# A change to a kernel

A Trainium2 kernel in Tile for eight cores. Each change is traced through the code before it is run; then its result is given, and at the end why.

## The inputs

From the reference program:

~~~python
kernel_name = 'mk_adj_resnorm_d2_adj_r2_4d058d'
~~~

The reference program's inputs, by name, type and shape, before any split over the cores:

~~~text
x: bfloat16 [3327, 256]
adj: bfloat16 [3327, 3327]
L0_gnn_Wks: bfloat16 [8, 256, 64]
L0_gnn_Wqs: bfloat16 [8, 256, 64]
L0_gnn_Wvs: bfloat16 [8, 256, 64]
L0_gnn_Wo: bfloat16 [8, 64, 256]
L1_gnn_W_sa: bfloat16 [256, 256]
L1_gnn_a_sa: bfloat16 [1, 512]
L1_gnn_W_gcnb: bfloat16 [256, 256]
L1_gnn_b_gcnb: bfloat16 [256]
L1_gnn_Wa: bfloat16 [1, 512]
L1_gnn_ba: bfloat16 [1]
L1_gnn_Wb: bfloat16 [1, 512]
L1_gnn_bb: bfloat16 [1]
~~~

## The kernel

This version passes the check below. Parts that the changes do not touch are left out, as marked.

~~~python
import concourse.bass as bass
from concourse import mybir
F32 = mybir.dt.float32
BF = mybir.dt.bfloat16
ACTF = mybir.ActivationFunctionType
ALU = mybir.AluOpType
RG = [list(range(8))]
N = 3327
D = 256
Q = 416
NT = 26
EYE = 1.0078125
EB = 22
LO, HI = 1e-20, 1e30
FE = mybir.ALL_ENGINES
QB = [(0, 128), (128, 128), (256, 128), (384, 32)]
def input_shard_spec():
    return {}
def kernel(tc, ins, outs):
    nc = tc.nc
    x, adj, out = ins["x"], ins["adj"], outs[0]
    Wq, Wk, Wv, Wo = (ins["L0_gnn_W" + s] for s in ("qs", "ks", "vs", "o"))
# ... lines 23 to 25 left out
    with pool as sb, psp as ps, epool as ep:
# ... lines 27 to 30 left out
        xq = sb.tile([128, 3, D], BF, name="xq")
        xq3 = sb.tile([32, D], BF, name="xq3")
        wq = sb.tile([128, 2, 8, 64], BF, name="wq")
        wk = sb.tile([128, 2, 8, 64], BF, name="wk")
        wv = sb.tile([128, 2, 8, 64], BF, name="wv")
        wo = sb.tile([128, 4, D + 8], BF, name="wo")
        xl = sb.tile([128, 2, D], BF, name="xl")
        arow = [(sb, ep)[k // 2].tile([104, 3328], BF, tag=("z", "u")[k // 2], bufs=2, name=f"arow{k}") for k in range(4)]
        arow3 = sb.tile([32, 3328], BF, tag="t3", name="arowl")
        blk = sb.tile([128, 3, 128], BF, name="blk")
        last = (pid * 2911 + 6) // 7 + 415
        def load_w(eng, w, src, h0, h1):
            for c in range(2):
                eng.dma_start(out=w[:, c, h0:h1], in_=src[h0:h1, c * 128:(c + 1) * 128, :].rearrange("h p k -> p h k"))
# ... lines 45 to 52 left out
        def load_adj(k):
            n = 103 if k == 3 else 104
            nc.sync.dma_start(out=arow[k][0:n, 0:N], in_=adj[bass.ds(pid * Q + 104 * k, n), :])
        load_adj(0)
        load_adj(1)
        ident = sb.tile([128, 128], BF, name="ident")
        eyec = sb.tile([128, 128], BF, name="eyec")
        ones = sb.tile([128, 128], BF, name="ones")
        identf = sb.tile([128, 128], F32, name="identf")
        epst = sb.tile([128, 1], F32, name="epst")
        s_all = sb.tile([128, 3, 4, 2], F32, name="s_all")
# ... lines 64 to 73 left out
        mhalf = sb.tile([128, 1], F32, name="mhalf")
        nc.vector.memset(mhalf[:], -0.5)
        warm = sb.tile([128, 1], BF, name="warm")
# ... lines 77 to 79 left out
        sel = sb.tile([128, 2], F32, name="sel")
        sel4 = sb.tile([128, 1], F32, name="sel4")
# ... lines 82 to 84 left out
        def spsum(dt=F32, n=512, name="s"):
            return ps.tile([128, 2, n], dt, tag="s", bufs=3, name=name)
        flip = [0]
        def bank(dt=F32, name="bk"):
            flip[0] ^= 1
            return ps.tile([128, 512 if dt == F32 else 1024], dt, tag=("o", "sm")[flip[0]], bufs=1, name=name)
        def cp(eng, dst, src):
            (eng.copy if eng is nc.scalar else eng.tensor_copy)(dst, src)
# ... lines 93 to 95 left out
        xqT = sb.tile([128, 2, Q], BF, name="xqT")
        xlT = sb.tile([128, 2, D], BF, name="xlT")
# ... lines 98 to 103 left out
        qTs = sb.tile([128, 4, Q], BF, name="qT")
        qT = [qTs[:, p] for p in range(4)]
        kvs = [sb.tile([128, 768], BF, name=f"kvs{p}") for p in range(4)]
        kvs0 = kvs[0]
        kv = sb.tile([128, 4, 8, 768], BF, name="kv")
        kvg = [kv[:, p] for p in range(4)]
        kl = sb.tile([128, 4, D], BF, name="kl")
        vl = sb.tile([128, 4, D], BF, name="vl")
        def proj(dst, w, p, src, n, eng):
            t = bank()
            for c in range(2):
                nc.tensor.matmul(t[:, 0:n], lhsT=w[:, c, 2 * p:2 * p + 2, :].rearrange("p h k -> p (h k)"), rhs=src[:, c, 0:n], start=(c == 0), stop=(c == 1))
            cp(eng, dst, t[:, 0:n])
# ... lines 117 to 125 left out
        def bc(i, dst, src, pat="R p f -> S p R f"):
            incs.append((i, cc.remote_dma_broadcast_einops(dst, src, remote_sem=cc.sems[i], repeat=pat), dst))
# ... lines 128 to 140 left out
        wsa = sb.tile([128, 2, D], BF, name="wsa")
        wgb = sb.tile([128, 2, 258], BF, name="wgb")
        asab = sb.tile([128, 2, D], BF, name="asab")
        w8 = sb.tile([128, 2, 8], BF, name="w8")
        w4, w4l = w8[:, :, 0:4], w8[:, :, 4:8]
        brow = sb.tile([1, 258], BF, name="brow")
# ... lines 147 to 153 left out
        nc.sync.dma_start(out=asab[:].rearrange("p a b -> p (a b)"), in_=ins["L1_gnn_a_sa"][0:1, :].to_broadcast([128, 512]))
        nc.sync.dma_start(out=brow[:, 0:256], in_=ins["L1_gnn_b_gcnb"][:].rearrange("(a b) -> a b", a=1))
        nc.sync.dma_start(out=brow[:, 256:257], in_=ins["L1_gnn_ba"][:].rearrange("(a b) -> a b", a=1))
        nc.sync.dma_start(out=brow[:, 257:258], in_=ins["L1_gnn_bb"][:].rearrange("(a b) -> a b", a=1))
        blk3 = sb.tile([32, 128], BF, name="blk3")
        svT = sb.tile([128, 4, 128], BF, name="svT")
        aT = sb.tile([128, NT, Q], BF, name="aT")
        al = sb.tile([104, 4, 2, 128], BF, name="al")
        def eye(k, eng):
            own = arow[k][:, bass.ds(pidv * Q + 104 * k, 104)]
            nc.vector.tensor_tensor(out=own, in0=own, in1=eyec[0:104, 0:104], op=ALU.max)
            eng.tensor_copy(al[:, k].rearrange("p j (r c) -> p (j r) c", c=32), arow[k][:].rearrange("p (r c) -> p r c", c=Q)[:, :, 384:416])
        def transpose_adj(k, engs, gs=(0, 1, 2)):
            for g in gs:
                pt = bank(BF, "pa")
                ts = list(range(9 * g, min(9 * g + 9, NT)))
                for i, t in enumerate(ts):
                    c0 = (t // 3) * Q + (t % 3) * 128
                    src = arow[k][:, c0:c0 + 128] if t < 24 else al[:, k, t - 24, :]
                    nc.tensor.transpose(pt[:, 104 * i:104 * i + 104], src, ident[0:104, 0:104])
                cp(engs[g], aT[:, ts[0]:ts[-1] + 1, 104 * k:104 * k + 104], pt[:, 0:104 * len(ts)].rearrange("p (a b) -> p a b", b=104))
        ats = sb.tile([128, 4, Q], BF, name="at")
        at = [ats[:, p] for p in range(4)]
        def kT(p, t):
            if t < 24:
                return kvg[p][:, t // 3, (t % 3) * 128:(t % 3) * 128 + 128]
            return kl[:, p, (t - 24) * 128:(t - 24) * 128 + 128]
        def vt(p, t):
            if t < 24:
                return kvg[p][:, t // 3, 384 + (t % 3) * 128:512 + (t % 3) * 128]
            return vl[:, p, (t - 24) * 128:(t - 24) * 128 + 128]
        acc = {}
        es = {}
        def qk(p, t):
            s = spsum(name="sc")
            for h in range(2):
                r = slice(64 * h, 64 * h + 64)
                nc.tensor.matmul(s[:, h, 0:Q], lhsT=kT(p, t)[r, :], rhs=qT[p][r, :], start=True, stop=True)
            e = es[p, t] = ep.tile([128, 2, Q], BF, tag="e", bufs=EB, name="e")
            nc.scalar.activation(e[:], s[:, :, 0:Q], ACTF.Exp, scale=0.125)
        def mask(p, t):
            e = es[p, t]
            nc.vector.tensor_tensor(out=e[:], in0=e[:], in1=aT[:, t:t + 1, :].to_broadcast([128, 2, Q]), op=ALU.mult)
        def av(p, t):
            if t == 0:
                acc[p] = (ps.tile([128, 512], F32, tag="o", bufs=1, name="o"), ps.tile([128, 512], F32, tag="sm", bufs=1, name="sm"))
            v = vt(p, t)
            for h in range(2):
                r = slice(64 * h, 64 * h + 64)
                nc.tensor.matmul(acc[p][0][r, 0:Q], lhsT=v[:, r], rhs=es[p, t][:, h, :], start=(t == 0), stop=(t == NT - 1))
            if t == NT - 1:
                oS = nrm[p] = [ep.tile([128, Q], F32, tag="oS", bufs=1, name="oS")]
                nc.vector.tensor_copy(oS[0][:], acc[p][0][:, 0:Q])
        def sums(p, t):
            for h in range(2):
                g = 32 * h + 64 * (t % 2)
                nc.tensor.matmul(acc[p][1][g:g + 32, 0:Q], lhsT=ones[:, 0:32], rhs=es[p, t][:, h, :], start=(t < 2), stop=(t >= NT - 2), tile_position=(0, g))
            if t == NT - 1:
                smS = ep.tile([128, Q], F32, tag="smS", bufs=1, name="smS")
                nrm[p].append(smS)
                if p < 3:
                    nc.vector.tensor_copy(smS[:], acc[p][1][:, 0:Q])
                else:
                    nc.scalar.copy(smS[:, 0:256], acc[p][1][:, 0:256])
                    nc.vector.tensor_copy(smS[:, 256:Q], acc[p][1][:, 256:Q])
        nrm = {}
        def norm_b(p):
            smS = nrm[p][1]
            st = spsum(name="st")[:, 0, 0:8]
            for b, (q0, n) in enumerate(QB):
                nc.tensor.matmul(st[0:n, 2 * b:2 * b + 2], lhsT=smS[:, q0:q0 + n], rhs=sel[:], start=True, stop=True)
            def post():
                sa = s_all[:, p].rearrange("p a b -> p (a b)")
                nc.vector.tensor_copy(sa[:, 0:6], st[:, 0:6])
                nc.vector.tensor_copy(sa[0:32, 6:8], st[0:32, 6:8])
                rr = ep.tile([128, 8], F32, tag="rr", bufs=2, name="rr")
                nc.vector.reciprocal(rr[:], sa)
                rp = ep.tile([128, 8, 64], F32, tag="rp", bufs=1, name="rp")
                nrm[p].append(rp)
                nc.vector.tensor_copy(rp[:], rr[:].unsqueeze(2).to_broadcast([128, 8, 64]))
            return post if p == 2 else post()
        def norm_c(p):
            oS, smS, rp = nrm[p]
            st = spsum(name="st")
            for b, (q0, n) in enumerate(QB):
                nc.tensor.transpose(st[:, 0, q0:q0 + n], rp[0:n, 2 * b:2 * b + 2, :].rearrange("p a b -> p (a b)"), identf[0:n, 0:n])
            def post():
                nc.vector.tensor_tensor(out=at[p], in0=oS[:], in1=st[:, 0, 0:Q], op=ALU.mult)
            return post if p == 2 else post()
        eye(0, nc.gpsimd)
        transpose_adj(0, (nc.scalar, nc.vector, nc.scalar))
        proj(qT[0], wq, 0, xqT, Q, nc.vector)
        eye(1, nc.gpsimd)
        transpose_adj(1, (nc.vector, nc.scalar, nc.vector))
        for i, inc, dst in incs:
            cc.wait_inc(cc.sems[i], inc, acquire=[dst])
        def xl_t():
            pt = bank(BF)
            for c in range(2):
                for j in range(2):
                    nc.tensor.transpose(pt[:, 256 * c + 128 * j:256 * c + 128 * j + 128], xl[:, j, 128 * c:128 * c + 128], ident[:])
            nc.vector.tensor_copy(xlT[:].rearrange("p a b -> p (a b)"), pt[:, 0:512])
        def mm(out, lhsT, rhs):
            for c in range(2):
                nc.tensor.matmul(out, lhsT=lhsT(c), rhs=rhs(c), start=(c == 0), stop=(c == 1))
        def w2(w, p):
            return lambda c: w[:, c, 2 * p:2 * p + 2, :].rearrange("p h k -> p (h k)")
        def kv_proj(p):
            t = spsum()
            mm(t[:, 0, 0:384], w2(wk, p), lambda c: xqT[:, c, 0:384])
            for b in range(3):
                mm(t[:, 1, 128 * b:128 * b + 128], lambda c: xqT[:, c, 128 * b:128 * b + 128], w2(wv, p))
            nc.vector.tensor_copy(kvs[p][:].rearrange("p (a b) -> p a b", b=384), t[:, :, 0:384])
        def ql_proj(p):
            t = spsum()
            if p:
                mm(t[:, 0, 0:Q], w2(wq, p), lambda c: xqT[:, c, :])
            mm(t[:, 1, 0:256], w2(wk, p), lambda c: xlT[:, c, :])
            for j in range(2):
                mm(t[:, 1, 256 + 128 * j:384 + 128 * j], lambda c: xlT[:, c, 128 * j:128 * j + 128], w2(wv, p))
            if p:
                nc.vector.tensor_copy(qT[p], t[:, 0, 0:Q])
            nc.vector.tensor_copy(kl[:, p, :], t[:, 1, 0:256])
            nc.vector.tensor_copy(vl[:, p, :], t[:, 1, 256:512])
        def eye_t(k, g):
            if g == 0:
                eye(k, nc.gpsimd)
            transpose_adj(k, (nc.vector,) * 3, (g,))
        def send(p):
            bc(p + 1, kvg[p], kvs[p][:])
            i, inc, dst = incs[-1]
            cc.wait_inc(cc.sems[i], inc, acquire=[dst])
        tiles = [(p, t) for p in range(4) for t in range(NT)]
        fill = {0: [xl_t], 2: [lambda: ql_proj(0)],
                7: [lambda: eye_t(2, 0)], 8: [lambda: eye_t(2, 1)], 9: [lambda: eye_t(2, 2)],
# ... lines 289 to 293 left out
        srg = sb.tile([128, 8, 3], F32, name="srg")
        srd = nc.dram_tensor("srd", [256, 1], F32)
        x1d = nc.dram_tensor("x1d", [256, D], BF)
        ex = {}
        def open_x1():
            ex["x1g"] = [ep.tile([128, 8, D], BF, tag="u", bufs=2, name=f"x1g{b}") for b in range(2)] + [sb.tile([128, 8, D], BF, tag="t3", name="x1g2")]
            ex["cm"] = tc.collective(replica_groups=RG, shared_outs=[srg[:], *(g[:] for g in ex["x1g"]), srd[:, :], x1d[:, :]], sems=6)
            ex["cc"] = ex["cm"].__enter__()
        def bcx(i, dst, src, pat="R p f -> S p R f"):
            c = ex["cc"]
            inc = c.remote_dma_broadcast_einops(dst, src, remote_sem=c.sems[i], repeat=pat)
            c.wait_inc(c.sems[i], inc, acquire=[dst])
        masked = [0]
        def masks(hi):
            for i in range(masked[0], min(hi, len(tiles))):
                mask(*tiles[i])
            masked[0] = hi
        wlr = sb.tile([128, 2, 2], F32, name="wlr")
        junk = sb.tile([128, D], F32, name="junk")
        wlf = sb.tile([128, 2, 2], F32, name="wlf")
        wsum = sb.tile([128, 4], F32, name="wsum")
        wof = sb.tile([128, 4, 4], F32, name="wof")
        def small():
            a3 = arow3[:].rearrange("p (r c) -> p r c", c=Q)
            nc.vector.tensor_copy(blk3[:].rearrange("p (r c) -> p r c", c=32), a3[:, bass.ds(pidv // 4 * 4, 4), 384:416])
            g = nc.gpsimd
            for c in range(2):
                for i in range(2):
                    g.tensor_tensor(out=junk[:], in0=wsa[:, c, :], in1=asab[:, i, :], op=ALU.mult)
                    n = D
                    while n > 1:
                        n //= 2
                        o = junk[:, 0:n] if n > 1 else wlr[:, c, i:i + 1]
                        g.tensor_tensor(out=o, in0=junk[:, 0:n], in1=junk[:, n:2 * n], op=ALU.add)
            g.tensor_copy(w4[:, :, 0:2], wlr[:])
            g.memset(w4l, 0.0)
            g.tensor_tensor(out=wlf[:], in0=wlr[:], in1=w4[:, :, 0:2], op=ALU.subtract)
            g.tensor_copy(w4l[:, :, 0:2], wlf[:])
        def small_w():
            pt = spsum(BF, 1024, "pw")
            for c in range(2):
                for p in range(4):
                    nc.tensor.transpose(pt[:, 0, 512 * c + 128 * p:512 * c + 128 * p + 128], wo[:, p, 128 * c:128 * c + 128], ident[:])
            woT = ep.tile([128, 8, 128], BF, tag="rp", bufs=1, name="woT")
            nc.vector.tensor_copy(woT[:].rearrange("p a b -> p (a b)"), pt[:, 0, :])
            return woT
        def small_x(woT):
            t = spsum(name="wx")
            for p in range(5):
                k = 0
                for c in range(2):
                    for w in (w4, w4l):
                        nc.tensor.matmul(t[:, 0, 4 * p:4 * p + 4], lhsT=(woT[:, 4 * c + p, :] if p < 4 else ones[:]), rhs=w[:, c, :], start=(k == 0), stop=(k == 3))
                        k += 1
            nc.vector.tensor_copy(wof[:].rearrange("p a b -> p (a b)"), t[:, 0, 0:16])
# ... lines 349 to 352 left out
        def small_t():
            pt = spsum(BF, 1024, "pa")
            for b in range(3):
                nc.tensor.transpose(pt[:, 0, 128 * b:128 * b + 128], blk[:, b, :], ident[:])
            nc.tensor.transpose(pt[:, 0, 384:416], blk3[:], ident[0:32, 0:32])
            nc.vector.tensor_copy(svT[:].rearrange("p a b -> p (a b)")[:, 0:Q], pt[:, 0, 0:Q])
        counts = [0, 0, 6, 6, 6, 8, 6, 6, 6, 4, 4, 6, 6, 6, 8, 6, 6]
        nxt = 0
        for j, n in enumerate(counts):
            group = tiles[nxt:nxt + n]
            nxt += n
            def scores(lo, hi):
                for i in range(lo, min(hi, len(tiles))):
                    qk(*tiles[i])
                    for f in fill.get(i, ()):
                        f()
# ... lines 369 to 382 left out
        def yp(b):
            return (ya, yb)[b // 2][0:QB[b][1], b % 2, 0:D]
        def y_mm(y, b, first, ps_):
            q0, n = QB[b]
            y = y[0:n, b % 2, 0:D + 8]
            for p in ps_:
                nc.tensor.matmul(y, lhsT=at[p][:, q0:q0 + n], rhs=wo[:, p, :], start=(p == 0), stop=(p == 3))
                if p == 0:
                    nc.tensor.matmul(y[:, 0:D], lhsT=ident[0:n, 0:n], rhs=(xq[:, b, :] if b < 3 else xq3[:]), start=False, stop=False)
                    for c in range(2):
                        nc.tensor.matmul(y[:, D:D + 8], lhsT=xqT[:, c, q0:q0 + n], rhs=w8[:, c, :], start=False, stop=False)
        ok = sb.tile([128, 33], F32, name="ok")
        okb = sb.tile([128, 1], BF, name="okb")
        bad = sb.tile([1, 1], mybir.dt.int32, name="bad")
        sv = s_all[:].rearrange("p a b c -> p (a b c)")
        nc.vector.tensor_scalar(out=ok[:, 0:24], in0=sv, scalar1=LO, scalar2=None, op0=ALU.is_ge)
        nc.vector.scalar_tensor_tensor(out=ok[:, 0:24], in0=sv, scalar=HI, in1=ok[:, 0:24], op0=ALU.is_le, op1=ALU.mult)
        nc.vector.tensor_reduce(out=ok[:, 32:33], in_=ok[:, 0:24], op=ALU.min, axis=mybir.AxisListType.X)
        qk(3, 24)
        qk(3, 25)
        masks(len(tiles))
        for g in (range(90, 98), range(98, 101), range(101, 104)):
            for i in g:
                av(*tiles[i])
            for i in g:
                sums(*tiles[i])
        mv = [sb.tile([128, 4, 2], F32, name=f"mv{i}") for i in range(2)]
        for m in mv:
            nc.vector.memset(m[:], 1.0)
        rs = [sb.tile([128, 4], F32, name=f"rs{i}") for i in range(2)]
        nm = [sb.tile([128, 4], F32, name="nm")]
        x1f = sb.tile([128, 4, D], F32, tag="z", bufs=2, name="x1f")
        x1b = sb.tile([128, 4, D], BF, name="x1b")
        x1l = sb.tile([128, 2, D], BF, name="x1l")
        srl = sb.tile([128, 2], F32, name="srl")
        sx = sb.tile([128, 4, 4], F32, name="sx")
        lr = ep.tile([128, 4, 128], F32, tag="rp2", bufs=1, name="lr")
        x1g = ex["x1g"]
        def ln_stats(k, b, z, n):
            st = ep.tile([128, 6], F32, tag="st", bufs=4, name="st")
            nc.vector.bn_stats(st[0:n, :], z)
            nc.vector.bn_aggr(mv[k][0:n, b, :], st[0:n, :])
        def rstd1(b, n):
            r = rs[1][0:n, b:b + 1]
            nc.vector.tensor_scalar_add(r, mv[1][0:n, b, 1:2], 1e-5)
            nc.gpsimd.tensor_tensor(out=r, in0=r, in1=mhalf[0:n, :], op=ALU.pow)
        def ln_apply(k, d, z, b, n, eng):
            if eng is nc.scalar:
                nc.scalar.activation(d, z, ACTF.Identity, scale=rs[k][0:n, b:b + 1], bias=nm[k][0:n, b:b + 1])
            else:
                eng.tensor_scalar(out=d, in0=z, scalar1=mv[k][0:n, b, 0:1], scalar2=rs[k][0:n, b:b + 1], op0=ALU.subtract, op1=ALU.mult)
        nc.scalar.activation(warm[:], epst[:], ACTF.Sqrt)
        oS, smS = nrm[3]
        st = ps.tile([128, 512], F32, tag="sm", bufs=1, name="st")
        QF = (0, 128, 256, 288)
        fp = spsum(name="fp")
        ya = spsum(name="ya")
        yb = spsum(name="yb")
        y_mm(ya, 0, True, range(3))
        for b, q0 in enumerate(QF):
            nc.tensor.matmul(st[:, Q + 2 * b:Q + 2 * b + 2], lhsT=smS[:, q0:q0 + 128], rhs=sel[:], start=True, stop=True)
        y_mm(ya, 1, True, range(3))
        y_mm(yb, 3, True, range(3))
        rr = ep.tile([128, 8], F32, tag="rr", bufs=2, name="rr")
        nc.vector.reciprocal(rr[:], st[:, Q:Q + 8])
        rp = ep.tile([128, 8, 64], F32, tag="rp", bufs=1, name="rp")
        nc.vector.tensor_copy(rp[:], rr[:].unsqueeze(2).to_broadcast([128, 8, 64]))
        nc.vector.tensor_scalar(out=ok[:, 24:32], in0=st[:, Q:Q + 8], scalar1=LO, scalar2=None, op0=ALU.is_ge)
        nc.vector.scalar_tensor_tensor(out=ok[:, 24:32], in0=st[:, Q:Q + 8], scalar=HI, in1=ok[:, 24:32], op0=ALU.is_le, op1=ALU.mult)
        nc.vector.tensor_reduce(out=okb[:], in_=ok[:, 24:33], op=ALU.min, axis=mybir.AxisListType.X)
        for b, q0 in enumerate(QF):
            nc.tensor.transpose(st[:, q0:q0 + 128], rp[:, 2 * b:2 * b + 2, :].rearrange("p a b -> p (a b)"), identf[:])
        y_mm(yb, 2, True, range(3))
        nc.tensor.matmul(fp[0:1, 0, 0:1], lhsT=okb[:], rhs=ones[:, 0:1], start=True, stop=True)
        def at3(b):
            q0, n = QB[b]
            nc.vector.tensor_tensor(out=at[3][:, q0:q0 + n], in0=oS[:, q0:q0 + n], in1=st[:, q0:q0 + n], op=ALU.mult)
        def stats0(b):
            n = QB[b][1]
            ln_stats(0, b, yp(b), n)
        def rstd0():
            r = rs[0][:]
            nc.scalar.activation(r, mv[0][:, :, 1], ACTF.Sqrt, bias=epst[:])
            t = ep.tile([128, 4, 4], F32, tag="st2", bufs=1, name="t")
            mu = mv[0][:, :, 0].unsqueeze(1).to_broadcast([128, 4, 4])
            nc.vector.tensor_tensor(out=t[:], in0=wsum[:].unsqueeze(2).to_broadcast([128, 4, 4]), in1=mu, op=ALU.mult)
            for k, op in ((0, ALU.subtract), (4, ALU.add)):
                lo = D + k
                nc.vector.tensor_tensor(out=t[:, :, 0:2], in0=ya[:, :, lo:lo + 4].rearrange("p b i -> p i b"), in1=t[:, :, 0:2], op=op)
                nc.vector.tensor_tensor(out=t[:, :, 2], in0=yb[:, 0, lo:lo + 4], in1=t[:, :, 2], op=op)
                nc.vector.tensor_tensor(out=t[0:32, :, 3], in0=yb[0:32, 1, lo:lo + 4], in1=t[0:32, :, 3], op=op)
            nc.vector.reciprocal(r, r)
            nc.vector.tensor_tensor(out=sx[:], in0=t[:], in1=r.unsqueeze(1).to_broadcast([128, 4, 4]), op=ALU.mult)
            nc.vector.scalar_tensor_tensor(out=nm[0][:], in0=mv[0][:, :, 0], scalar=-1.0, in1=r, op0=ALU.mult, op1=ALU.mult)
        def fallback():
            top = sb.tile([128, 2, Q], F32, tag="t2", name="top")[:]
            fb = sb.tile([128, 2, 2, Q], F32, tag="z", bufs=2, name="fb")
            sm, mb = fb[:, 0], fb[:, 1]
            bias = ep.tile([128, 1, Q], F32, tag="e", bufs=EB, name="bias")
            e = ep.tile([128, 2, Q], BF, tag="e", bufs=EB, name="fe")
            mx = ep.tile([128, 4], F32, tag="rr", bufs=2, name="mx")
            mxr = ep.tile([128, 4, 128], F32, tag="rp", bufs=1, name="mxr")
            tp, o, den = yb, acc[3][0], st
            qc = ep.tile([128, 1, Q], BF, tag="e", bufs=EB, name="qc")
            kc = ep.tile([128, 2, 128], BF, tag="e", bufs=EB, name="kc")
            def masked_scores(p, t):
                if isinstance(t, tuple):
                    r, b = t
                    src = kv[:, bass.ds(p, 1), bass.ds(r, 1), :].rearrange("p a r (c n) -> p (a r c) n", c=2)
                    nc.scalar.copy(kc[:], src[:, :, 128 * b:128 * b + 128])
                    a = aT[:, bass.ds(r * 3 + b, 1), :]
                else:
                    for i, w in enumerate((kl, vl)):
                        nc.scalar.copy(kc[:, i:i + 1, :], w[:, bass.ds(p, 1), 128 * (t - 24):128 * (t - 24) + 128])
                    a = aT[:, t:t + 1, :]
                for h in range(2):
                    r = slice(64 * h, 64 * h + 64)
                    nc.tensor.matmul(ya[:, h, 0:Q], lhsT=kc[r, 0, :], rhs=qc[r, 0, :], start=True, stop=True)
                nc.vector.tensor_scalar(out=bias[:], in0=a, scalar1=-1.0, scalar2=10.24, op0=ALU.add, op1=ALU.mult)
                nc.vector.scalar_tensor_tensor(out=bias[:], in0=bias[:], scalar=1e30, in1=bias[:], op0=ALU.mult, op1=ALU.min)
                nc.vector.tensor_tensor(out=sm, in0=ya[:, :, 0:Q], in1=bias[:].to_broadcast([128, 2, Q]), op=ALU.add)
            def largest(p, t):
                masked_scores(p, t)
                nc.vector.tensor_tensor(out=top, in0=top, in1=sm, op=ALU.max)
            def attend(p, t, first=False, last_=False):
                masked_scores(p, t)
                nc.vector.tensor_tensor(out=sm, in0=sm, in1=mb, op=ALU.subtract)
                nc.scalar.activation(e[:], sm, ACTF.Exp, scale=0.125)
                for h in range(2):
                    r = slice(64 * h, 64 * h + 64)
                    nc.tensor.matmul(o[r, 0:Q], lhsT=kc[:, 1, r], rhs=e[:, h, :], start=first, stop=last_)
                for h in range(2):
                    r = slice(64 * h, 64 * h + 64)
                    nc.tensor.matmul(den[r, 0:Q], lhsT=ones[:, 0:64], rhs=e[:, h, :], start=first, stop=last_)
            with tc.For_i(0, 4) as p:
                nc.vector.memset(top, -3e38)
# ... lines 519 to 524 left out
                for h in range(2):
                    for b, q0 in enumerate(QF):
                        nc.tensor.transpose(tp[:, 0, 128 * b:128 * b + 128], top[:, h, q0:q0 + 128], identf[:])
                    nc.vector.tensor_reduce(out=mx[:], in_=tp[:, 0, :].rearrange("p (a b) -> p a b", b=128), op=ALU.max, axis=mybir.AxisListType.X)
                    nc.vector.tensor_copy(mxr[:], mx[:].unsqueeze(2).to_broadcast([128, 4, 128]))
                    for b, q0 in enumerate(QF):
                        nc.tensor.transpose(tp[:, 1, q0:q0 + 128], mxr[:, b, :], identf[:])
                    nc.vector.tensor_copy(mb[:, h, :], tp[:, 1, 0:Q])
                attend(p, 24, first=True)
                with tc.For_i(0, 8) as r:
                    for b in range(3):
                        attend(p, (r, b))
                attend(p, 25, last_=True)
                nc.vector.reciprocal(top[:, 0, :], den[:, 0:Q])
                nc.vector.tensor_tensor(out=ats[:, bass.ds(p, 1), :], in0=o[:, 0:Q].unsqueeze(1), in1=top[:, 0:1, :], op=ALU.mult)
            for b in range(4):
                y_mm((ya, yb)[b // 2], b, True, range(4))
        for b in range(4):
            at3(b)
        y_mm(ya, 0, False, (3,))
        y_mm(ya, 1, False, (3,))
        y_mm(yb, 2, False, (3,))
        y_mm(yb, 3, False, (3,))
        nc.vector.tensor_scalar(out=bad[:], in0=fp[0:1, 0, 0:1], scalar1=127.5, scalar2=None, op0=ALU.is_lt)
        for b in range(4):
            stats0(b)
        rstd0()
        def keep_warm(k):
            for i in range(k):
                nc.tensor.matmul(fp[:, 1, 0:Q], lhsT=ones[:], rhs=xqT[:, 0, :], start=True, stop=True)
        keep_warm(6)
        flag = nc.values_load(bad[0:1, 0:1], engines=FE, skip_runtime_bounds_check_because="a comparison gives 0 or 1")
        with tc.If(flag != 0, preferred_fallthrough_block=False):
            fallback()
            for b in range(4):
                stats0(b)
            rstd0()
        def apply0(b, eng):
            n = QB[b][1]
            ln_apply(0, x1b[0:n, b, :], yp(b), b, n, eng)
        slp = ps.tile([128, 512], F32, tag="sm", bufs=1, name="slp")
        keep_warm(2)
        apply0(0, nc.scalar)
        nc.vector.tensor_copy(lr[:], sx[:, 0, :].unsqueeze(2).to_broadcast([128, 4, 128]))
        apply0(1, nc.vector)
        bcx(0, srg[:], sx[:, 1, 0:3])
        bcx(2, x1g[0][:], x1b[:, 0, :])
        bcx(1, srd[:, :], sx[0:32, 1, 3:4], "R p f -> S (R p) f")
        bcx(3, x1g[1][:], x1b[:, 1, :])
        apply0(2, nc.scalar)
        apply0(3, nc.vector)
        nc.scalar.activation(warm[:], epst[:], ACTF.Exp)
        bcx(4, x1g[2][:], x1b[:, 2, :])
        bcx(5, x1d[:, :], x1b[0:32, 3, :], "R p f -> S (R p) f")
        ex["cm"].__exit__(None, None, None)
        nc.sync.dma_start(out=srl[:], in_=srd[:, :].rearrange("(j p) f -> p (j f)", p=128))
        nc.sync.dma_start(out=x1l[:], in_=x1d[:, :].rearrange("(j p) f -> p j f", p=128))
        for b, (q0, n) in enumerate(QB):
            nc.tensor.transpose(slp[:, q0:q0 + n], lr[0:n, b, :], identf[0:n, 0:n])
        keep_warm(4)
# ... lines 585 to 587 left out
        def x1t(t):
            return x1g[t % 3][:, t // 3, :] if t < 24 else x1l[:, t - 24, :]
        order = [3 * r + b for b in range(3) for r in range(8)] + [24, 25]
        cl = sb.tile([128, 1, Q], BF, name="cl")
        nc.scalar.activation(cl[:, 0, :], slp[:, 0:Q], ACTF.Exp, scale=-0.01)
        def x1_res(b):
            n = QB[b][1]
            ln_apply(0, x1f[0:n, b, :], yp(b), b, n, nc.scalar)
        es = {}
        ets = []
        for g in range(NT // 2):
            a, b = order[2 * g:2 * g + 2]
            et = ep.tile([128, 2, Q], BF, tag="e", bufs=EB, name="et")
            es[a], es[b] = et[:, 0, :], et[:, 1, :]
            ets.append(et)
        POOL_E = (3, 5, 6, 8, 9, 11, 12)
        e1s = [ep.tile([128, 2, Q], BF, tag="e", bufs=EB, name="e1") for k in range(5)]
        def pre(g, eng):
            a, b = order[2 * g:2 * g + 2]
            eng.tensor_tensor(out=ets[g][:], in0=aT[:, a:b + 1:b - a, :], in1=cl[:].to_broadcast([128, 2, Q]), op=ALU.mult)
        for g in POOL_E:
            pre(g, nc.gpsimd)
        for g in range(3):
            pre(g, nc.vector)
        nsr = sb.tile([128, 26], F32, name="nsr")
        dsr = sb.tile([128, 26], F32, name="dsr")
        aA = spsum(name="aA")
        for i, t in enumerate(order):
            for c in range(2):
                nc.tensor.matmul(aA[:, c, 0:Q], lhsT=x1t(t)[:, 128 * c:128 * c + 128], rhs=aT[:, t, :], start=(i == 0), stop=(i == NT - 1))
        gA = sb.tile([128, 2, Q], BF, name="gA")
        gE = sb.tile([128, 2, Q], BF, name="gE")
        sES = sb.tile([128, Q], F32, name="sES")
        rden = sb.tile([128, 4], F32, name="rden")
        gate = sb.tile([128, 4, 2], F32, name="gate")
        t2 = sb.tile([128, 4, D], F32, tag="t2", name="t2")
        z2 = sb.tile([128, 4, D], F32, tag="z", bufs=2, name="z2")
        ob = sb.tile([128, 4, D], BF, name="ob")
        PARTS = [(0, 256, (0, 1)), (256, 160, (2, 3))]
        aE = {}
        sE = {}
        def att(part, tt):
            q0, n, _ = PARTS[part]
            if part not in aE:
                aE[part] = spsum(name="aE")
                sE[part] = ps.tile([128, 512], F32, tag=("o", "sm")[part], bufs=1, name="sE")
            for i in tt:
                t = order[i]
                for c in range(2):
                    nc.tensor.matmul(aE[part][:, c, 0:n], lhsT=x1t(t)[:, 128 * c:128 * c + 128], rhs=es[t][:, q0:q0 + n], start=(i == 0), stop=(i == NT - 1))
                if i % 4 == 3 or i == NT - 1:
                    for k in range(i - i % 4, i + 1):
                        q = 32 * (k % 4)
                        nc.tensor.matmul(sE[part][q:q + 32, 0:n], lhsT=ones[:, 0:32], rhs=es[order[k]][:, q0:q0 + n], start=(k < 4), stop=(k >= NT - 4), tile_position=(0, q))
        def conv(b):
            q0, n = QB[b]
            fb = spsum(name="fb")[0:n, 0, 0:258]
            for c in range(2):
                nc.tensor.matmul(fb, lhsT=gA[:, c, q0:q0 + n], rhs=wgb[:, c, :], start=(c == 0), stop=False)
            nc.tensor.matmul(fb, lhsT=ones[0:1, 0:n], rhs=brow[:], start=False, stop=True)
            g = gate[0:n, b, :]
            nc.vector.tensor_tensor(out=g, in0=fb[:, 256:258], in1=sx[0:n, 2:4, b], op=ALU.add)
            nc.scalar.activation(g, g, ACTF.Tanh, scale=0.5)
            nc.gpsimd.tensor_scalar(out=g, in0=g, scalar1=0.5, scalar2=0.5, op0=ALU.mult, op1=ALU.add)
            nc.scalar.activation(t2[0:n, b, :], fb[:, 0:D], ACTF.Copy, scale=gate[0:n, b, 1:2])
        def prep(part):
            q0, n, _ = PARTS[part]
            nc.scalar.copy(sES[:, q0:q0 + n], sE[part][:, 0:n])
            nc.vector.tensor_copy(gE[:, 0, q0:q0 + n], aE[part][:, 0, 0:n])
            nc.vector.tensor_copy(gE[:, 1, q0:q0 + n], aE[part][:, 1, 0:n])
        fa = {}
        def mix(b):
            q0, n = QB[b]
            f = fa[b] = spsum(name="fa")
            nc.tensor.matmul(f[0:n, 1, 0:1], lhsT=sES[:, q0:q0 + n], rhs=sel4[:], start=True, stop=True)
            for c in range(2):
                nc.tensor.matmul(f[0:n, 0, 0:D], lhsT=gE[:, c, q0:q0 + n], rhs=wsa[:, c, :], start=(c == 0), stop=(c == 1))
        def out1(b):
            n = QB[b][1]
            f = fa[b]
            rd = rden[0:n, b:b + 1]
            nc.vector.tensor_scalar_add(rd, f[0:n, 1, 0:1], 1e-5)
            nc.vector.reciprocal(rd, rd)
            nc.vector.tensor_tensor(out=rd, in0=rd, in1=gate[0:n, b, 0:1], op=ALU.mult)
            z = z2[0:n, b, :]
            nc.vector.scalar_tensor_tensor(out=z, in0=f[0:n, 0, 0:D], scalar=rd, in1=t2[0:n, b, :], op0=ALU.mult, op1=ALU.add)
            nc.scalar.activation(z, z, ACTF.Tanh, scale=0.5)
        def out2(b):
            n = QB[b][1]
            z = z2[0:n, b, :]
            nc.vector.scalar_tensor_tensor(out=z, in0=z, scalar=0.5, in1=x1f[0:n, b, :], op0=ALU.mult, op1=ALU.add)
            ln_stats(1, b, z, n)
        def out3(b):
            n = QB[b][1]
            rstd1(b, n)
            ln_apply(1, ob[0:n, b, :], z2[0:n, b, :], b, n, nc.vector)
        og = kv[:, 1].rearrange("p r (b d) -> p r b d", b=3)
        od = nc.dram_tensor("od", [256, D], BF)
        def send_out(b):
            c = occ
            dst, src, pat = (og[:, :, b, :], ob[:, b, :], "R p f -> S p R f") if b < 3 else (od[:, :], ob[0:32, 3, :], "R p f -> S (R p) f")
            inc = c.remote_dma_broadcast_einops(dst, src, remote_sem=c.sems[b], repeat=pat)
            c.wait_inc(c.sems[b], inc, acquire=[dst])
        def store(b):
            if b < 3:
                r7 = out[7 * Q + 128 * b:7 * Q + 128 * b + 128, :]
                nc.sync.dma_start(out=out[0:7 * Q, :].rearrange("(r q) d -> r q d", q=Q)[:, 128 * b:128 * b + 128, :].rearrange("r q d -> q r d"), in_=og[:, 0:7, b, :])
                nc.sync.dma_start(out=r7, in_=og[:, 7, b, :])
            else:
                nc.scalar.dma_start(out=out[0:7 * Q, :].rearrange("(r q) d -> r q d", q=Q)[:, 384:416, :], in_=od[0:224, :].rearrange("(r q) d -> r q d", q=32))
                nc.scalar.dma_start(out=out[7 * Q + 384:N, :], in_=od[224:255, :])
        nc.scalar.activation(nsr[:, 0:24], srg[:].rearrange("p r b -> p (r b)"), ACTF.Copy, scale=-1.0)
        nc.scalar.activation(dsr[:, 0:24], srg[:].rearrange("p r b -> p (r b)"), ACTF.Exp, scale=-0.01)
        with tc.collective(replica_groups=RG, shared_outs=[og, od[:, :]], sems=4) as occ:
            for i, t in enumerate(order):
                if i == 22:
                    nc.scalar.activation(nsr[:, 24:26], srl[:], ACTF.Copy, scale=-1.0)
                    nc.scalar.activation(dsr[:, 24:26], srl[:], ACTF.Exp, scale=-0.01)
                if i % 2 == 0:
                    e1t = e1s[i // 2 % 5]
                nc.scalar.activation(e1t[:, i % 2, :], slp[:, 0:Q], ACTF.Exp, bias=nsr[:, t:t + 1], scale=-1.0)
                nc.vector.tensor_scalar(out=es[t], in0=es[t], scalar1=dsr[:, t:t + 1], scalar2=None, op0=ALU.mult)
                if i % 2 == 1:
                    g = i // 2 + 3
                    if g < NT // 2 and g not in POOL_E:
                        pre(g, nc.vector)
                    nc.vector.tensor_tensor(out=ets[i // 2][:], in0=ets[i // 2][:], in1=e1t[:], op=ALU.min)
                if 9 <= i < 13:
                    x1_res(i - 9)
                if i == 17:
                    nc.scalar.copy(gA[:, 0, :], aA[:, 0, 0:Q])
                    nc.scalar.copy(gA[:, 1, :], aA[:, 1, 0:Q])
                if i in (19, 21, 23, 25):
                    k = (i - 19) // 2
                    att(0, range(5 * k, 5 * k + 5))
                    conv(k)
            att(0, range(20, NT))
            prep(0)
            att(1, range(0, 4))
            mix(0)
            mix(1)
            out1(0)
            out1(1)
            out2(0)
            out2(1)
            out3(0)
            send_out(0)
            store(0)
            out3(1)
            send_out(1)
            store(1)
            att(1, range(4, NT))
            prep(1)
            mix(3)
            mix(2)
            out1(3)
            out1(2)
            out2(3)
            out2(2)
            out3(3)
            send_out(3)
            store(3)
            out3(2)
            send_out(2)
            store(2)
        sched.__exit__(None, None, None)
~~~

## The check

Each version is built for the chip and then run in the instruction-level simulator with its race detector on. The run must end, and the outputs must be finite and agree with the reference within bounds. A version can fail by a data race, a semaphore race, a deadlock, NaN or inf, wrong values, a read of memory that it has not written, or a refusal by the build. The simulator fills memory that was never written with NaN and refuses most reads of bytes that still belong to an earlier tile. Tile gives a tile its slot at its first write; tiles of one tag take their slots in the order in which the code first writes them, while other ready work may be reordered; a deadlock over slots is found when the kernel is built. The race detector takes semaphore waits and drains, with what follows from them, as order. Queue order serves between TensorE's matmuls and transposes, except in the row-tile case below; on another engine it does not order a compute instruction's write after an earlier compute instruction's read, whatever the distance. It also counts as data races, when nothing orders them, two engines on one PSUM bank and 32-partition quadrant, reads included; two matmuls from different row tiles of one tiling mode into one bank and quadrant; and two Pool instructions in which different Q7 cores both read or both write the same 16 partitions, the cores being counted from each operand's start partition. A wait on an engine's compute instruction covers its earlier compute instructions. Most reads of SBUF or PSUM bytes last written under another tensor's name are refused, padding included.

## Change 1, to the kernel above

~~~diff
--- before.py
+++ after.py
@@ -422,10 +422,6 @@
             st = ep.tile([128, 6], F32, tag="st", bufs=4, name="st")
             nc.vector.bn_stats(st[0:n, :], z)
             nc.vector.bn_aggr(mv[k][0:n, b, :], st[0:n, :])
-        def rstd1(b, n):
-            r = rs[1][0:n, b:b + 1]
-            nc.vector.tensor_scalar_add(r, mv[1][0:n, b, 1:2], 1e-5)
-            nc.gpsimd.tensor_tensor(out=r, in0=r, in1=mhalf[0:n, :], op=ALU.pow)
         def ln_apply(k, d, z, b, n, eng):
             if eng is nc.scalar:
                 nc.scalar.activation(d, z, ACTF.Identity, scale=rs[k][0:n, b:b + 1], bias=nm[k][0:n, b:b + 1])
@@ -619,68 +615,85 @@
         gE = sb.tile([128, 2, Q], BF, name="gE")
         sES = sb.tile([128, Q], F32, name="sES")
         rden = sb.tile([128, 4], F32, name="rden")
-        gate = sb.tile([128, 4, 2], F32, name="gate")
+        gate = sb.tile([128, 2, 4], F32, name="gate")
         t2 = sb.tile([128, 4, D], F32, tag="t2", name="t2")
         z2 = sb.tile([128, 4, D], F32, tag="z", bufs=2, name="z2")
         ob = sb.tile([128, 4, D], BF, name="ob")
-        PARTS = [(0, 256, (0, 1)), (256, 160, (2, 3))]
+        PARTS = [(0, 256), (256, 160)]
         aE = {}
         sE = {}
-        def att(part, tt):
-            q0, n, _ = PARTS[part]
-            if part not in aE:
-                aE[part] = spsum(name="aE")
-                sE[part] = ps.tile([128, 512], F32, tag=("o", "sm")[part], bufs=1, name="sE")
-            for i in tt:
+        fb = {}
+        fa = {}
+        def att(part, lo, hi, sums_):
+            q0, n = PARTS[part]
+            for i in range(lo, hi):
                 t = order[i]
                 for c in range(2):
                     nc.tensor.matmul(aE[part][:, c, 0:n], lhsT=x1t(t)[:, 128 * c:128 * c + 128], rhs=es[t][:, q0:q0 + n], start=(i == 0), stop=(i == NT - 1))
-                if i % 4 == 3 or i == NT - 1:
-                    for k in range(i - i % 4, i + 1):
-                        q = 32 * (k % 4)
-                        nc.tensor.matmul(sE[part][q:q + 32, 0:n], lhsT=ones[:, 0:32], rhs=es[order[k]][:, q0:q0 + n], start=(k < 4), stop=(k >= NT - 4), tile_position=(0, q))
+            for k in range(*sums_):
+                q = 32 * (k % 4)
+                nc.tensor.matmul(sE[part][q:q + 32, 0:n], lhsT=ones[:, 0:32], rhs=es[order[k]][:, q0:q0 + n], start=(k < 4), stop=(k >= NT - 4), tile_position=(0, q))
+        def open_part(part):
+            aE[part] = spsum(name="aE")
+            sE[part] = ps.tile([128, 512], F32, tag=("o", "sm")[part], bufs=1, name="sE")
         def conv(b):
             q0, n = QB[b]
-            fb = spsum(name="fb")[0:n, 0, 0:258]
-            for c in range(2):
-                nc.tensor.matmul(fb, lhsT=gA[:, c, q0:q0 + n], rhs=wgb[:, c, :], start=(c == 0), stop=False)
-            nc.tensor.matmul(fb, lhsT=ones[0:1, 0:n], rhs=brow[:], start=False, stop=True)
-            g = gate[0:n, b, :]
-            nc.vector.tensor_tensor(out=g, in0=fb[:, 256:258], in1=sx[0:n, 2:4, b], op=ALU.add)
-            nc.scalar.activation(g, g, ACTF.Tanh, scale=0.5)
-            nc.gpsimd.tensor_scalar(out=g, in0=g, scalar1=0.5, scalar2=0.5, op0=ALU.mult, op1=ALU.add)
-            nc.scalar.activation(t2[0:n, b, :], fb[:, 0:D], ACTF.Copy, scale=gate[0:n, b, 1:2])
+            f = fb[b // 2][0:n, b % 2, 0:D]
+            for c in range(2):
+                nc.tensor.matmul(f, lhsT=gA[:, c, q0:q0 + n], rhs=wgb[:, c, 0:D], start=(c == 0), stop=False)
+            nc.tensor.matmul(f, lhsT=ones[0:1, 0:n], rhs=brow[:, 0:D], start=False, stop=True)
+        def gates_mm():
+            g = fb[0][:, 0, 264:272]
+            for b, (q0, n) in enumerate(QB):
+                o = g[0:n, 2 * b:2 * b + 2]
+                for c in range(2):
+                    nc.tensor.matmul(o, lhsT=gA[:, c, q0:q0 + n], rhs=wgb[:, c, 256:258], start=(c == 0), stop=False)
+                nc.tensor.matmul(o, lhsT=ones[0:1, 0:n], rhs=brow[:, 256:258], start=False, stop=True)
+        def gates():
+            g = fb[0][:, 0, 264:272].rearrange("p (b i) -> p i b", i=2)
+            nc.vector.tensor_tensor(out=gate[:, :, 0:3], in0=g[:, :, 0:3], in1=sx[:, 2:4, 0:3], op=ALU.add)
+            nc.vector.tensor_tensor(out=gate[0:32, :, 3], in0=g[0:32, :, 3], in1=sx[0:32, 2:4, 3], op=ALU.add)
+            nc.scalar.activation(gate[:], gate[:], ACTF.Tanh, scale=0.5)
+            nc.vector.tensor_scalar(out=gate[:], in0=gate[:], scalar1=0.5, scalar2=0.5, op0=ALU.mult, op1=ALU.add)
+        def gated(b):
+            n = QB[b][1]
+            nc.scalar.activation(t2[0:n, b, :], fb[b // 2][0:n, b % 2, 0:D], ACTF.Copy, scale=gate[0:n, 1, b:b + 1])
         def prep(part):
-            q0, n, _ = PARTS[part]
-            nc.scalar.copy(sES[:, q0:q0 + n], sE[part][:, 0:n])
-            nc.vector.tensor_copy(gE[:, 0, q0:q0 + n], aE[part][:, 0, 0:n])
+            q0, n = PARTS[part]
+            nc.scalar.copy(gE[:, 0, q0:q0 + n], aE[part][:, 0, 0:n])
             nc.vector.tensor_copy(gE[:, 1, q0:q0 + n], aE[part][:, 1, 0:n])
-        fa = {}
+            nc.vector.tensor_copy(sES[:, q0:q0 + n], sE[part][:, 0:n])
         def mix(b):
             q0, n = QB[b]
-            f = fa[b] = spsum(name="fa")
-            nc.tensor.matmul(f[0:n, 1, 0:1], lhsT=sES[:, q0:q0 + n], rhs=sel4[:], start=True, stop=True)
-            for c in range(2):
-                nc.tensor.matmul(f[0:n, 0, 0:D], lhsT=gE[:, c, q0:q0 + n], rhs=wsa[:, c, :], start=(c == 0), stop=(c == 1))
-        def out1(b):
-            n = QB[b][1]
-            f = fa[b]
-            rd = rden[0:n, b:b + 1]
-            nc.vector.tensor_scalar_add(rd, f[0:n, 1, 0:1], 1e-5)
-            nc.vector.reciprocal(rd, rd)
-            nc.vector.tensor_tensor(out=rd, in0=rd, in1=gate[0:n, b, 0:1], op=ALU.mult)
-            z = z2[0:n, b, :]
-            nc.vector.scalar_tensor_tensor(out=z, in0=f[0:n, 0, 0:D], scalar=rd, in1=t2[0:n, b, :], op0=ALU.mult, op1=ALU.add)
-            nc.scalar.activation(z, z, ACTF.Tanh, scale=0.5)
-        def out2(b):
-            n = QB[b][1]
-            z = z2[0:n, b, :]
-            nc.vector.scalar_tensor_tensor(out=z, in0=z, scalar=0.5, in1=x1f[0:n, b, :], op0=ALU.mult, op1=ALU.add)
-            ln_stats(1, b, z, n)
-        def out3(b):
-            n = QB[b][1]
-            rstd1(b, n)
-            ln_apply(1, ob[0:n, b, :], z2[0:n, b, :], b, n, nc.vector)
+            f = fa[b // 2]
+            for c in range(2):
+                nc.tensor.matmul(f[0:n, b % 2, 0:D], lhsT=gE[:, c, q0:q0 + n], rhs=wsa[:, c, :], start=(c == 0), stop=(c == 1))
+        def den(b):
+            q0, n = QB[b]
+            nc.tensor.matmul(fa[b // 2][0:n, b % 2, D:D + 1], lhsT=sES[:, q0:q0 + n], rhs=sel4[:], start=True, stop=True)
+        def out_a(part):
+            r = rden[:, 2 * part:2 * part + 2]
+            nc.vector.tensor_scalar_add(r, fa[part][:, :, D], 1e-5)
+            nc.vector.reciprocal(r, r)
+            nc.vector.tensor_tensor(out=r, in0=r, in1=gate[:, 0, 2 * part:2 * part + 2], op=ALU.mult)
+            for b in (2 * part, 2 * part + 1):
+                n = QB[b][1]
+                z = z2[0:n, b, :]
+                nc.vector.scalar_tensor_tensor(out=z, in0=fa[part][0:n, b % 2, 0:D], scalar=rden[0:n, b:b + 1], in1=t2[0:n, b, :], op0=ALU.mult, op1=ALU.add)
+                nc.scalar.activation(z, z, ACTF.Tanh, scale=0.5)
+        def out_b(part):
+            for b in (2 * part, 2 * part + 1):
+                n = QB[b][1]
+                z = z2[0:n, b, :]
+                nc.vector.scalar_tensor_tensor(out=z, in0=z, scalar=0.5, in1=x1f[0:n, b, :], op0=ALU.mult, op1=ALU.add)
+                ln_stats(1, b, z, n)
+            r = rs[1][:, 2 * part:2 * part + 2]
+            nc.vector.tensor_scalar_add(r, mv[1][:, 2 * part:2 * part + 2, 1], 1e-5)
+            nc.gpsimd.tensor_tensor(out=r, in0=r, in1=mhalf[:].to_broadcast([128, 2]), op=ALU.pow)
+            for b in (2 * part, 2 * part + 1):
+                n = QB[b][1]
+                ln_apply(1, ob[0:n, b, :], z2[0:n, b, :], b, n, nc.vector)
+                send_out(b)
         og = kv[:, 1].rearrange("p r (b d) -> p r b d", b=3)
         od = nc.dram_tensor("od", [256, D], BF)
         def send_out(b):
@@ -703,8 +716,9 @@
                 if i == 22:
                     nc.scalar.activation(nsr[:, 24:26], srl[:], ACTF.Copy, scale=-1.0)
                     nc.scalar.activation(dsr[:, 24:26], srl[:], ACTF.Exp, scale=-0.01)
-                if i % 2 == 0:
-                    e1t = e1s[i // 2 % 5]
+                    nc.scalar.copy(gA[:, 0, :], aA[:, 0, 0:Q])
+                    nc.scalar.copy(gA[:, 1, :], aA[:, 1, 0:Q])
+                e1t = e1s[i // 2 % 5]
                 nc.scalar.activation(e1t[:, i % 2, :], slp[:, 0:Q], ACTF.Exp, bias=nsr[:, t:t + 1], scale=-1.0)
                 nc.vector.tensor_scalar(out=es[t], in0=es[t], scalar1=dsr[:, t:t + 1], scalar2=None, op0=ALU.mult)
                 if i % 2 == 1:
@@ -714,40 +728,43 @@
                     nc.vector.tensor_tensor(out=ets[i // 2][:], in0=ets[i // 2][:], in1=e1t[:], op=ALU.min)
                 if 9 <= i < 13:
                     x1_res(i - 9)
-                if i == 17:
-                    nc.scalar.copy(gA[:, 0, :], aA[:, 0, 0:Q])
-                    nc.scalar.copy(gA[:, 1, :], aA[:, 1, 0:Q])
-                if i in (19, 21, 23, 25):
-                    k = (i - 19) // 2
-                    att(0, range(5 * k, 5 * k + 5))
-                    conv(k)
-            att(0, range(20, NT))
+            open_part(0)
+            att(0, 0, 13, (0, 12))
+            fb[0] = spsum(name="fb")
+            conv(0)
+            gates_mm()
+            conv(1)
+            gates()
+            gated(0)
+            gated(1)
+            att(0, 13, NT, (12, NT))
             prep(0)
-            att(1, range(0, 4))
+            open_part(1)
+            att(1, 0, 8, (0, 0))
+            fa[0] = spsum(name="fa")
             mix(0)
             mix(1)
-            out1(0)
-            out1(1)
-            out2(0)
-            out2(1)
-            out3(0)
-            send_out(0)
+            den(0)
+            den(1)
+            out_a(0)
+            out_b(0)
+            fb[1] = spsum(name="fb")
+            conv(2)
+            conv(3)
+            gated(2)
+            gated(3)
             store(0)
-            out3(1)
-            send_out(1)
             store(1)
-            att(1, range(4, NT))
+            att(1, 8, 13, (0, 12))
+            att(1, 13, NT, (12, NT))
             prep(1)
+            fa[1] = spsum(name="fa")
+            mix(2)
             mix(3)
-            mix(2)
-            out1(3)
-            out1(2)
-            out2(3)
-            out2(2)
-            out3(3)
-            send_out(3)
+            den(2)
+            den(3)
+            out_a(1)
+            out_b(1)
             store(3)
-            out3(2)
-            send_out(2)
             store(2)
         sched.__exit__(None, None, None)
~~~

### Trace

1. Diff, in order.
 - `rstd1` goes; its work moves into `out_b`.
 - `gate` changes from [128, 4, 2] to [128, 2, 4], same bytes. `PARTS` loses its third field.
 - `att` takes explicit ranges; `open_part` makes `aE` (tag "s") and `sE` (tags "o", "sm").
 - `conv` writes 256 columns of a shared `fb[b // 2]`. `gates_mm` writes columns 264:272 of `fb[0]` bank 0. `gates` computes the gate, which `gated` reads.
 - `prep` swaps engines. `mix`/`den` fill `fa[b // 2]`. `out_a`/`out_b` work on two blocks at a time.
 - The `gA` copies move from i == 17 to i == 22, and the tail is reordered.

2. Slots of tag "s", three buffers. Could the new holding times close a cycle? Before the tail, `fp`, `ya` and `yb` hold the slots. `aA` needs one after `keep_warm(4)` ends with `fp`. `ya` and `yb` are last read by `x1_res(0..3)` at i = 9..12, so `aE[0]` and `fb[0]` can take them. `aE[1]` takes what `aA` leaves after the `gA` copies at i = 22. `fa[0]` follows `fb[0]` after `gated(1)`. `fb[1]` follows `aE[0]` after `prep(0)`, or another freed slot. `fa[1]` follows `aE[1]` after `prep(1)` or `fa[0]` after `out_a(0)`. Every release comes from code earlier than the write that needs it, so no cycle forms. `sE[0]` in "o" follows `acc[3][0]`; `sE[1]` in "sm" follows `slp`, last read at i = 25.

3. Does one group's start flag spoil another in a shared bank? `conv(0)` finishes columns 0:256 of `fb[0]` bank 0 before `gates_mm` opens columns 264:272 with `start=(c == 0)`. The Trainium skill's PSUM page says first_mm clears the has_written bits over bank and quadrants, not the data. For b = 0 to 3, each two-column group finishes with the `ones[0:1, 0:n]` matmul before the next starts, and `conv(0)` has already stopped. The same holds for `mix(0)`, then `den(0)` on column 256 in that bank. The partial sums stand. `sE` is also fine: k = 0..3 start the four quadrants, and k = 22..25 stop them.

4. Index counts of `att`. Part 0: i = 0..12 with sums 0..11, then 13..25 with sums 12..25; 26 tiles and 26 sums. Part 1: 0..7 with none, 8..12 with sums 0..11, 13..25 with 12..25; again 26. At sums 0..11 in part 1 every `es` tile has been written by the loop. Nothing is skipped.

5. `out_b` names `send_out`, defined below it: is the name bound at call time? The calls come inside the `with`, after both `send_out` and `occ` exist. The send order 0, 1, 2, 3 is the same on all cores, each on its own `c.sems[b]`, with its own `wait_inc`. `store(0)` and `store(1)` come after both sends, and `store(3)`, `store(2)` after theirs. No unmatched wait.

6. `out_b` reads `mv[1][:, 2:4, 1]` on 128 partitions, though `ln_stats(1, 3, ...)` writes 32 rows only. The line `nc.vector.memset(m[:], 1.0)` covers the rest. The pow reads `mhalf[:].to_broadcast([128, 2])`, set on all 128 rows, in SBUF, which GpSimd can reach. `ob[0:n, b, :]` stays within the n rows.

7. `gates` by rows. `nc.vector.tensor_tensor(out=gate[:, :, 0:3], ...)` writes blocks 0..2 on 128 partitions. `gate[0:32, :, 3]` is written on 32 partitions. In PSUM, `g[:, :, 0:3]` was written by `gates_mm` on 128 rows for b = 0, 1, 2 and `g[0:32, :, 3]` on 32 for b = 3, so those reads are covered. Next comes `nc.scalar.activation(gate[:], gate[:], ACTF.Tanh, scale=0.5)`, over all of [128, 2, 4]. Who writes `gate[32:128, :, 3]` first? `gate` is made as `gate = sb.tile([128, 2, 4], F32, name="gate")`, with its own tag, after the last omitted lines; every later line is printed and none clears it. So 96 partitions × 2 words are read never written. The old code used `g = gate[0:n, b, :]` with n = 32 for block 3, which kept the read inside. The tensor_scalar that follows reads those words too, by then as Tanh output.

8. `out_a(1)` by rows. `den(3)` has q0 = 384, n = 32, and writes `fa[1][0:32, 1, 256:257]`. `mix(3)` writes `fa[1][0:32, 1, 0:256]`. Then `nc.vector.tensor_scalar_add(r, fa[part][:, :, D], 1e-5)` reads `fa[1][0:128, 0:2, 256]`. Partitions 32..127 of bank 1, column 256, are not written under `fa[1]`. Whichever slot `fa[1]` took, an earlier "s" tile had it: column 256 of bank 1 was written on 128 partitions by, for example, `aA` (columns 0:416) or earlier `qk` scores. Those bytes belong to another tile, and such a read is refused. For `out_a(0)` the blocks are 0 and 1, both of 128 rows, so that call is covered.

9. Does the stray data reach an output? `rden[0:n, b:b + 1]`, `gate[0:n, 1, b:b + 1]` and the `z2`/`ob` slices use n = 32 for block 3, so the bad rows stay in scratch. The output numbers would be right; the reads themselves are the fault.

10. Remaining places. In `prep` the ScalarE copy reads `aE` bank 0 and VectorE bank 1, different banks. `gated(0)` (ScalarE) reads `fb[0]` bank 0, which the VectorE reads in `gates` also touch, but it needs the gate those reads produce. `gated(1)` uses bank 1. Each VectorE instruction has one PSUM tensor input: in `out_a`, `fa` is in PSUM while `rden` and `t2` are in SBUF. Legal.

11. Weighing. The Tanh over `gate[:]` is met first, on every schedule, and reads never-written words. The `fa[1]` read follows later, equally certain, and touches an earlier tile's bytes. If the first showed only as NaN in scratch, it could be counted as NaN on the way; the second is still a refused read. The forecast is a failure by a read of memory not written.

Verdict before the run: it reads memory that it has not written, or goes out of bounds (chance of passing: 4 in 100).

### Result

The version read memory that it had not written, or went out of bounds.

~~~text
concourse.bass_interp.WorkerFailure: Worker process crashed during simulation: 1 (exit code 1), 2 (exit code 1), 3 (exit code 1), 4 (exit code 1), 5 (exit code 1), 6 (exit code 1), 7 (exit code 1), 8 (exit code 1)
Worker 1 raised RuntimeError: Attempt to read data for sbuf tensor gate_2177 (id: 236) accessed memory that's partially uninitialized
(The other workers' errors are in this exception's `raised`, and on stderr.)
~~~

## Trying a fix

Step 7 found this fault: the message's tensor `gate` (printed as `gate_2177`) is partially uninitialized at `gate[32:128, :, 3]`. Every word needs a first write. Step 8's same slip needs block 3's sums read on 32 rows, with the rest of `rden` set.

~~~diff
--- before.py
+++ after.py
@@ -616,5 +616,7 @@
         sES = sb.tile([128, Q], F32, name="sES")
         rden = sb.tile([128, 4], F32, name="rden")
+        nc.vector.memset(rden[:], 1.0)
         gate = sb.tile([128, 2, 4], F32, name="gate")
+        nc.vector.memset(gate[:], 0.0)
         t2 = sb.tile([128, 4, D], F32, tag="t2", name="t2")
         z2 = sb.tile([128, 4, D], F32, tag="z", bufs=2, name="z2")
@@ -674,5 +676,7 @@
         def out_a(part):
             r = rden[:, 2 * part:2 * part + 2]
-            nc.vector.tensor_scalar_add(r, fa[part][:, :, D], 1e-5)
+            for b in (2 * part, 2 * part + 1):
+                n = QB[b][1]
+                nc.vector.tensor_scalar_add(rden[0:n, b:b + 1], fa[part][0:n, b % 2, D:D + 1], 1e-5)
             nc.vector.reciprocal(r, r)
             nc.vector.tensor_tensor(out=r, in0=r, in1=gate[:, 0, 2 * part:2 * part + 2], op=ALU.mult)
~~~

The two memsets give all 128 rows of `gate` and `rden` finite values, and the per-block add reads only the rows that `den(b)` wrote, 128 or 32. The later full-tile Tanh, reciprocal and product then meet written words. The memsets bring no new tile and no semaphore of a collective. What remains is a fault in the rearranged tail that the first stop hid, such as a race around `send_out`; the printed lines show none. Chance of passing: 88 in 100.

The patched version passed the check.

The run confirms that both mended places together satisfy the check; neither hunk was tested alone, and the patched version was not run on a chip. The memsets fill spare rows that no output uses, so they only quiet the check, and the merged denominator add is given up. "Every word needs a first write" is too strong: for `gate` it would do to slice each read of block 3 to 32 rows, which means the Tanh, the `tensor_scalar` after it and the product with `gate` in `out_a(1)`. The message names no rows; those come from the code.

## Why change 1 failed

The deciding rule is the checker's, stated with the check: for most reads, bytes must be written, under the tile that is read, before they are read. Before the change, `g = gate[0:n, b, :]` and `f[0:n, 1, 0:1]` kept each read to its block's n rows.

On a chip the stale words would stay in their own partitions: `gated` reads `gate[0:n, 1, b:b + 1]` and `out_a` uses `rden[0:n, b:b + 1]`, with n = 32 for block 3. No output depends on them, so only the checker objects (not run).

The trace in hindsight. The forecast was right. Step 7 decided it, and step 11 put that read first. The named tensor agrees.

Step 8 named a second place, the read `fa[part][:, :, D]` on rows 32 to 127 of bank 1 for part 1. The result of the change does not settle it, since the run stopped earlier. The patched version does not have that read: it takes `fa[part][0:n, b % 2, D:D + 1]` block by block, and sets the spare `rden` rows with `nc.vector.memset(rden[:], 1.0)`. No run tested that part by itself.

Step 7's claim that no line clears `gate` holds for the printed code.

To carry over. When per-block operations sliced to n rows are merged into one operation over all blocks, check the short last block: each partition that the merged read covers needs a write before it, in the new SBUF tile as in the PSUM tile.
